# DeepFM inference: embedding lookups, factorization-machine term, two hidden layers, sigmoid

A Trainium2 kernel in raw Bass, and a series of changes to it. Each change is traced through the code, then its result is given.

The kernel scores 2048 rows in four blocks of 512. For the first seven fields it picks embedding rows by matmul: VectorE and ScalarE build gate tiles from the index codes, TensorE multiplies them with split high and low tables into the PSUM tensors `cand[0]` and `cand[1]`, and VectorE selects, sums and squares the result with ScalarE over 28 jobs. The other fields are gathered row by row from the table by GpSimd into a ring of three `rows` buffers, and reduced into `g_sum` and `g_sq`. TensorE then folds both parts into `bank_a` and `bank_b`, and the dense layers and the sigmoid follow per block, with the last block split so that its final tile can come late. Each engine runs its own program, and explicit semaphores such as `gates_used`, `sq_summed`, `reduced` and `x_made` order all shared buffers.

## The inputs

The reference program's inputs, by name, type and shape:

~~~text
r_ds_input: float32 [2048, 13]
r_sp_input: int32 [2048, 26]
L0_rec_emb_tables: float32 [26, 12500, 32]
L0_rec_lin_tables: float32 [26, 12500, 1]
L0_rec_lin_w: float32 [1, 13]
L0_rec_lin_b: float32 [1]
L0_rec_w1: float32 [256, 45]
L0_rec_b1: float32 [256]
L0_rec_w2: float32 [128, 256]
L0_rec_b2: float32 [128]
L0_rec_fw: float32 [1, 128]
L0_rec_fb: float32 [1]
~~~

## The kernel

This version passes the check below.

~~~python
import concourse.bass as bass
from concourse import mybir
from contextlib import ExitStack
def build_deep_fm(nc, dense_rows, sparse, cols, table, tabs, w1x, w2t, b2c, fwc, wlx, out):
    fp32 = mybir.dt.float32
    bf16 = mybir.dt.bfloat16
    f32r = mybir.dt.float32r
    i32 = mybir.dt.int32
    ALU = mybir.AluOpType
    ACT = mybir.ActivationFunctionType
    AX = mybir.AxisListType
    P = 128
    X, B = dense_rows.shape[0] + 33, dense_rows.shape[1]
    TILES = B // P
    F = sparse.shape[1] // TILES
    CATS = table.shape[0] // F
    W = table.shape[1]
    E = W - 1
    H1 = w1x.shape[1]
    H2 = w2t.shape[1]
    HC = H1 // P
    MMF = tabs.shape[0]
    GF = F - MMF
    J, PARTS, CW, CHUNKS = 11, 3, 11, 9
    M = J * CW + 1
    TW = CHUNKS * PARTS * M
    assert tabs.shape[2] == TW
    TB = 4
    N = TB * P
    BLOCKS = TILES // TB
    RING = 3
    SLOTS = 16
    R = MMF * TILES
    VALUE = [-4, -3, -2, -1, 1, 2, 3, 4, 5]
    ORDER = [1, 2, 3, 0, 8, 4, 5, 6, 7]
    DVE_GATES = 3
    ENDS = 2
    ACT_GATES = CHUNKS - DVE_GATES
    MIDDLE = ACT_GATES - ENDS
    PIECES = 3
    PC = CHUNKS // PIECES
    LO, VAL, SUB = range(3)
    JOBS = [(f, b) for f in range(MMF - 2) for b in range(BLOCKS)]
    FULL = len(JOBS)
    JOBS += [(MMF - 2, 0), (MMF - 2, 1), (MMF - 1, 0), (MMF - 1, 1),
             (MMF - 2, 2), (MMF - 1, 2), (MMF - 2, 3), (MMF - 1, 3)]
    NJ = len(JOBS)
    LAST_OF = [JOBS.index((MMF - 1, b)) for b in range(BLOCKS)]
    CASTS = {}
    for f in range(1, MMF - 1):
        for g in range(PIECES):
            CASTS[(f - 1) * BLOCKS + g] = [(f, g)]
    CASTS[FULL] = [(MMF - 1, 0), (MMF - 1, 1)]
    CASTS[FULL + 1] = [(MMF - 1, 2)]
    TILE_AT = {}
    for t in range(12):
        TILE_AT[2 * t + 2] = t
    TILE_AT[25], TILE_AT[26], TILE_AT[27] = 12, 13, 14
    LAST = TILES - 1
    SPLIT = GF - 4
    FOLD_AFTER = {FULL + 3: 0, FULL + 4: 1, FULL + 6: 2}
    LAYERS_IN = {FULL + 4: 0, FULL + 5: 1, FULL + 7: 2}
    COLS = [slice(0, N)] * 3 + [slice(0, N - P), slice(N - P, N)]
    BLOCK = [0, 1, 2, 3, 3]
    codes_dram = nc.dram_tensor("codes_dram", (3, R, P), bf16).ap()
    ctx = ExitStack()
    with ctx:
        def sb(name, shape, dt=fp32):
            return ctx.enter_context(nc.sbuf_tensor(name, shape, dt))
        def pb(name, shape, dt=fp32):
            return ctx.enter_context(nc.psum_tensor(name, shape, dt))
        def sem(name):
            return ctx.enter_context(nc.semaphore(name))
        field_base = sb("field_base", [P, F], i32)
        idx_raw = sb("idx_raw", [P, TILES * F], i32)
        idx_wrap = sb("idx_wrap", [P, TILES * F], i32)
        row_idx = sb("row_idx", [P, TILES * F], i32)
        rows = [sb(f"rows{k}", [P, GF * W]) for k in range(RING)]
        squares = sb("squares", [P, GF * E])
        g_sum = sb("g_sum", [P, TILES + 1, W])
        g_sq = sb("g_sq", [P, TILES + 1, E])
        col_raw = sb("col_raw", [R, P], i32)
        col_wrap = sb("col_wrap", [R, P], i32)
        col_hi = sb("col_hi", [R, P], i32)
        col_chunk = sb("col_chunk", [R, P], i32)
        col_code = sb("col_code", [R, 3, P], bf16)
        codes = [sb(f"codes{k}", [P, 3, N], bf16) for k in range(3)]
        where = [sb(f"where{k}", [P, N], bf16) for k in range(2)]
        all_one = sb("all_one", [P, N], bf16)
        distance = sb("distance", [P, MIDDLE, N], bf16)
        gates = sb("gates", [P, SLOTS, N], f32r)
        bias = sb("bias", [P, ACT_GATES + 1])
        part_i = sb("part_i", [P, 1], i32)
        sub_i = sb("sub_i", [P, 1], i32)
        part_id = sb("part_id", [P, 1])
        sub_id = sb("sub_id", [P, 1])
        stage = sb("stage", [P, TW])
        high = [sb(f"high{k}", [P, CHUNKS, PARTS, M], f32r) for k in range(2)]
        low = [sb(f"low{k}", [P, CHUNKS, PARTS, M], f32r) for k in range(2)]
        picked = sb("picked", [M, PARTS, N])
        acc = sb("acc", [M, BLOCKS, PARTS, N])
        sq_acc = sb("sq_acc", [M, BLOCKS, PARTS, N])
        ident = sb("ident", [P, P])
        fold = sb("fold", [P, PARTS, W])
        fold_part = sb("fold_part", [P, CW])
        xT = sb("xT", [X, B])
        w1_sb = sb("w1_sb", [X, H1])
        w2_sb = sb("w2_sb", [P, HC, H2])
        b2_sb = sb("b2_sb", [H2, 1])
        fw_sb = sb("fw_sb", [H2, 1])
        wl_sb = sb("wl_sb", [X, 1])
        h1 = stage[:, 0:HC * N].rearrange("p (c n) -> p c n", n=N)
        h2 = stage[:, HC * N:(HC + 1) * N]
        sum_sq = stage[0:E, (HC + 1) * N:(HC + 2) * N]
        y = stage[0:1, (HC + 2) * N:(HC + 2) * N + B] if TW >= (HC + 2) * N + B else sb("y", [1, B])
        cand = [pb(f"cand{k}", [P, PARTS, N]) for k in range(2)]
        bank_a = pb("bank_a", [P, N])
        bank_b = pb("bank_b", [P, N])
        TAIL = (cand[0][:, 0, :], cand[0][:, 1, :], cand[0][:, 2, :], cand[1][:, 0, :])
        H1A, H1B, H2P, YP = ([pick] * 3 + [tail] * 2 for pick, tail in zip((bank_a, bank_b, bank_a, bank_b), TAIL))
        idx_in = sem("idx_in")
        cols_in = sem("cols_in")
        weights_in = sem("weights_in")
        stage_in = sem("stage_in")
        first_in = [sem(f"first_in{g}") for g in range(PIECES)]
        codes_out = sem("codes_out")
        codes_in = [sem(f"codes_in{k}") for k in range(3)]
        made_ids = sem("made_ids")
        made_ident = sem("made_ident")
        consts_made = sem("consts_made")
        fold_step = sem("fold_step")
        idx_step = sem("idx_step")
        idx_set = sem("idx_set")
        col_step = sem("col_step")
        high_made = sem("high_made")
        low_made = sem("low_made")
        where_made = sem("where_made")
        distance_made = sem("distance_made")
        dve_gates = sem("dve_gates")
        act_gates = sem("act_gates")
        gates_used = sem("gates_used")
        cand_free = sem("cand_free")
        summed = sem("summed")
        picked_squared = sem("picked_squared")
        sq_summed = sem("sq_summed")
        gathered = [sem(f"gathered{k}") for k in range(RING)]
        gathered_end = sem("gathered_end")
        squared = sem("squared")
        reduced = sem("reduced")
        folded = sem("folded")
        sums_squared = sem("sums_squared")
        x_made = sem("x_made")
        h1_done = sem("h1_done")
        h1_made = sem("h1_made")
        h2_done = sem("h2_done")
        h2_made = sem("h2_made")
        y_done = sem("y_done")
        y_made = sem("y_made")
        stored = sem("stored")
        block = ctx.enter_context(nc.Block())
        @block.sync
        def _(sp):
            sp.dma_start(idx_raw[:, :], sparse).then_inc(idx_in, 16)
            sp.dma_start(col_raw[:, :], cols).then_inc(cols_in, 16)
            S = TW // PIECES
            for g in range(PIECES):
                sp.dma_start(stage[:, g * S:(g + 1) * S], tabs[0, :, g * S:(g + 1) * S]).then_inc(first_in[g], 16)
            sp.dma_start(xT[W:X, :], dense_rows).then_inc(weights_in, 16)
            sp.dma_start(w1_sb[:, :], w1x).then_inc(weights_in, 16)
            sp.dma_start(w2_sb[:, :, :], w2t.rearrange("(c p) n -> p c n", p=P)).then_inc(weights_in, 16)
            sp.dma_start(b2_sb[:, :], b2c).then_inc(weights_in, 16)
            sp.dma_start(fw_sb[:, :], fwc).then_inc(weights_in, 16)
            sp.dma_start(wl_sb[:, :], wlx).then_inc(weights_in, 16)
            sp.wait_ge(col_step, 11)
            sp.dma_start(codes_dram.rearrange("q r p -> r q p"), col_code[:, :, :]).then_inc(codes_out, 16)
            sp.wait_ge(codes_out, 16)
            def load_codes(j):
                f, b = JOBS[j]
                src = codes_dram[:, f * TILES + b * TB:f * TILES + (b + 1) * TB, :].rearrange("q t p -> q (t p)")
                sp.dma_start(codes[j % 3][:, :, :], src.unsqueeze(0).broadcast_to([P, 3, N])
                             ).then_inc(codes_in[j % 3], 16)
            for j in range(3):
                load_codes(j)
            for f in range(1, MMF):
                sp.wait_ge(low_made, f * PIECES)
                sp.dma_start(stage[:, :], tabs[f, :, :]).then_inc(stage_in, 16)
                for j in range((f - 1) * BLOCKS + 3, min(f * BLOCKS + 3, NJ)):
                    sp.wait_ge(cand_free, j - 2)
                    load_codes(j)
            for j in range((MMF - 1) * BLOCKS + 3, NJ):
                sp.wait_ge(cand_free, j - 2)
                load_codes(j)
            for m in range(BLOCKS + 1):
                sp.wait_ge(y_made, m + 1)
                c = slice(BLOCK[m] * N + COLS[m].start, BLOCK[m] * N + COLS[m].stop)
                sp.dma_start(out[c, :].rearrange("n o -> o n"), y[:, c]).then_inc(stored, 16)
            sp.wait_ge(stored, 16 * (BLOCKS + 1))
        @block.gpsimd
        def _(pool):
            pool.iota(field_base[:, :], pattern=[[CATS, F]], base=0, channel_multiplier=0).then_inc(made_ids, 1)
            pool.iota(part_i[:, :], pattern=[[0, 1]], base=0, channel_multiplier=1).then_inc(made_ids, 1)
            pool.memset(ident[:, :], 0.0).then_inc(made_ident, 1)
            pool.wait_ge(made_ident, 1)
            pool.affine_select(out=ident[:, :], in_=ident[:, :], compare_op=ALU.not_equal, fill=1.0,
                               base=0, pattern=[[-1, P]], channel_multiplier=1).then_inc(made_ident, 1)
            for t in range(TILES):
                if t < 2:
                    pool.wait_ge(idx_set, t + 1)
                if t >= RING:
                    pool.wait_ge(reduced, 2 * (t - RING + 1))
                pool.nop(nofuse=True)
                for g in range(GF):
                    at = t * F + MMF + g
                    pool.indirect_dma_start(
                        out=rows[t % RING][:, g * W:(g + 1) * W], out_offset=None, in_=table[:, :],
                        in_offset=bass.IndirectOffsetOnAxis(ap=row_idx[:, at:at + 1], axis=0),
                    ).then_inc(gathered_end if t == LAST and g >= SPLIT else gathered[t % RING], 16)
        @block.vector
        def _(dve):
            def table_rows(step, t0, t1):
                c = slice(t0 * F, t1 * F)
                nc.vector.tensor_scalar(idx_wrap[:, c], idx_raw[:, c], 0, CATS, ALU.is_lt,
                                        ALU.mult).then_inc(idx_step, 1)
                dve.wait_ge(idx_step, step + 1)
                nc.vector.scalar_tensor_tensor(idx_wrap[:, c], idx_raw[:, c], CATS - 1, idx_wrap[:, c], ALU.min,
                                               ALU.add).then_inc(idx_step, 1)
                dve.wait_ge(idx_step, step + 2)
                nc.vector.scalar_tensor_tensor(
                    row_idx[:, c].rearrange("p (t f) -> p t f", f=F), idx_wrap[:, c].rearrange("p (t f) -> p t f", f=F),
                    0, field_base[:, :].unsqueeze(1).broadcast_to([P, t1 - t0, F]), ALU.max, ALU.add).then_inc(idx_set, 1)
            def make_where(j):
                dve.wait_ge(codes_in[j % 3], 16 * (j // 3 + 1))
                if j >= 2:
                    dve.wait_ge(act_gates, (j - 1) * ACT_GATES)
                nc.vector.scalar_tensor_tensor(where[j % 2][:, :], codes[j % 3][:, LO, :], part_id[:, 0:1],
                                               codes[j % 3][:, VAL, :], ALU.is_equal, ALU.mult).then_inc(where_made, 1)
            def make_gates(j):
                dve.wait_ge(where_made, j + 1)
                for k in range(DVE_GATES):
                    g = j * CHUNKS + k
                    if g >= SLOTS:
                        dve.wait_ge(gates_used, g - SLOTS + 1)
                    nc.vector.scalar_tensor_tensor(gates[:, g % SLOTS, :], where[j % 2][:, :], float(VALUE[ORDER[k]]),
                                                   all_one[:, :], ALU.is_equal, ALU.mult).then_inc(dve_gates, 1)
            def low_piece(f, g):
                dve.wait_ge(high_made, f * PIECES + g + 1)
                c = slice(g * PC, (g + 1) * PC)
                s = slice(g * PC * PARTS * M, (g + 1) * PC * PARTS * M)
                nc.vector.tensor_tensor(low[f % 2][:, c, :, :].rearrange("p c q m -> p (c q m)"), stage[:, s],
                                        high[f % 2][:, c, :, :].rearrange("p c q m -> p (c q m)"),
                                        ALU.subtract).then_inc(low_made, 1)
            def pick(j):
                f, b = JOBS[j]
                into = acc[:, b, :, :] if f == 0 else picked[:, :, :]
                dve.wait_ge(gates_used, (j + 1) * CHUNKS)
                if j > BLOCKS:
                    dve.wait_ge(sq_summed, j - BLOCKS)
                nc.vector.scalar_tensor_tensor(
                    into, codes[j % 3][0:M, SUB, :].unsqueeze(1).broadcast_to([M, PARTS, N]), sub_id[0:M, 0:1],
                    cand[j % 2][0:M, :, :], ALU.is_equal, ALU.mult).then_inc(cand_free, 1)
                if f > 0:
                    dve.wait_ge(cand_free, j + 1)
                    nc.vector.tensor_tensor(acc[:, b, :, :], acc[:, b, :, :], picked[:, :, :],
                                            ALU.add).then_inc(summed, 1)
            def add_squares(j):
                f, b = JOBS[j]
                dve.wait_ge(picked_squared, j + 1)
                if f > 0:
                    nc.vector.tensor_tensor(sq_acc[:, b, :, :], sq_acc[:, b, :, :], picked[:, :, :],
                                            ALU.add).then_inc(sq_summed, 1)
            def sum_rows(t, at, f0, f1):
                nc.vector.tensor_reduce(g_sum[:, at, :], rows[t % RING][:, f0 * W:f1 * W]
                                        .rearrange("p (f w) -> p w f", w=W), AX.X, ALU.add).then_inc(reduced, 1)
                dve.wait_ge(squared, at + 1)
                nc.vector.tensor_reduce(g_sq[:, at, :], squares[:, f0 * E:f1 * E]
                                        .rearrange("p (f e) -> p e f", e=E), AX.X, ALU.add).then_inc(reduced, 1)
            def make_x(m):
                w = COLS[m]
                c = slice(BLOCK[m] * N + w.start, BLOCK[m] * N + w.stop)
                dve.wait_ge(sums_squared, m + 1)
                nc.vector.tensor_tensor(xT[0:E, c], sum_sq[:, w], bank_b[0:E, w], ALU.subtract).then_inc(x_made, 1)
            dve.wait_ge(idx_in, 16)
            dve.wait_ge(made_ids, 1)
            table_rows(0, 0, 1)
            nc.vector.memset(all_one[:, :], 1.0).then_inc(consts_made, 1)
            for k in range(ACT_GATES):
                c = ORDER[DVE_GATES + k]
                nc.vector.memset(bias[:, k:k + 1], (-4.0 if c == 8 else -3.0) if k < ENDS else -float(VALUE[c])
                                 ).then_inc(consts_made, 1)
            nc.vector.memset(bias[:, ACT_GATES:ACT_GATES + 1], 1.0).then_inc(consts_made, 1)
            dve.wait_ge(made_ids, 2)
            nc.vector.tensor_copy(part_id[:, :], part_i[:, :]).then_inc(consts_made, 1)
            nc.vector.tensor_scalar(sub_i[:, :], part_i[:, :], 373, None, ALU.mult).then_inc(consts_made, 1)
            dve.wait_ge(cols_in, 16)
            nc.vector.tensor_scalar(col_wrap[:, :], col_raw[:, :], 0, CATS, ALU.is_lt, ALU.mult).then_inc(col_step, 1)
            dve.wait_ge(col_step, 1)
            nc.vector.scalar_tensor_tensor(col_wrap[:, :], col_raw[:, :], CATS - 1, col_wrap[:, :], ALU.min,
                                           ALU.add).then_inc(col_step, 1)
            dve.wait_ge(col_step, 2)
            nc.vector.tensor_scalar(col_raw[:, :], col_wrap[:, :], 0, None, ALU.max).then_inc(col_step, 1)
            dve.wait_ge(col_step, 3)
            nc.vector.tensor_scalar(col_wrap[:, :], col_raw[:, :], P - 1, None, ALU.bitwise_and).then_inc(col_step, 1)
            nc.vector.tensor_scalar(col_hi[:, :], col_raw[:, :], 7, None, ALU.arith_shift_right).then_inc(col_step, 1)
            dve.wait_ge(col_step, 5)
            nc.vector.tensor_copy(col_code[:, LO, :], col_wrap[:, :]).then_inc(col_step, 1)
            nc.vector.tensor_scalar(col_raw[:, :], col_hi[:, :], 373, None, ALU.mult).then_inc(col_step, 1)
            dve.wait_ge(col_step, 7)
            nc.vector.tensor_scalar(col_chunk[:, :], col_raw[:, :], 12, None, ALU.arith_shift_right).then_inc(col_step, 1)
            dve.wait_ge(col_step, 8)
            nc.vector.scalar_tensor_tensor(col_code[:, SUB, :], col_chunk[:, :], -J, col_hi[:, :], ALU.mult,
                                           ALU.add).then_inc(col_step, 1)
            nc.vector.scalar_tensor_tensor(col_raw[:, :], col_chunk[:, :], 4, col_chunk[:, :], ALU.is_ge,
                                           ALU.add).then_inc(col_step, 1)
            dve.wait_ge(col_step, 10)
            nc.vector.tensor_scalar(col_code[:, VAL, :], col_raw[:, :], 4, None, ALU.subtract).then_inc(col_step, 1)
            table_rows(2, 1, TILES)
            dve.wait_ge(consts_made, ACT_GATES + 4)
            nc.vector.tensor_scalar(sub_i[:, :], sub_i[:, :], 12, None, ALU.arith_shift_right).then_inc(consts_made, 1)
            dve.wait_ge(consts_made, ACT_GATES + 5)
            nc.vector.tensor_copy(sub_id[:, :], sub_i[:, :]).then_inc(consts_made, 1)
            nc.vector.memset(fold[:, :, :], 0.0).then_inc(fold_step, 1)
            dve.wait_ge(made_ident, 2)
            nc.vector.tensor_reduce(fold_part[:, :], ident[:, 0:J * CW].rearrange("p (s j) -> p j s", j=CW), AX.X,
                                    ALU.add).then_inc(fold_step, 1)
            dve.wait_ge(fold_step, 2)
            for q in range(PARTS):
                nc.vector.tensor_copy(fold[:, q, q * CW:(q + 1) * CW], fold_part[:, :]).then_inc(fold_step, 1)
            dve.wait_ge(consts_made, ACT_GATES + 6)
            low_piece(0, 0)
            make_where(0)
            make_gates(0)
            low_piece(0, 1)
            low_piece(0, 2)
            make_where(1)
            dve.wait_ge(weights_in, 16 * 6)
            nc.vector.tensor_scalar(w1_sb[0:E, :], w1_sb[0:E, :], 0.5, None, ALU.mult).then_inc(fold_step, 1)
            for j in range(NJ):
                if j + 1 < NJ:
                    make_gates(j + 1)
                pick(j)
                if j + 2 < NJ:
                    make_where(j + 2)
                for f, g in CASTS.get(j, ()):
                    low_piece(f, g)
                if j in TILE_AT:
                    t = TILE_AT[j]
                    dve.wait_ge(gathered[t % RING], (t // RING + 1) * 16 * GF)
                    sum_rows(t, t, 0, GF)
                add_squares(j)
                if j in FOLD_AFTER:
                    make_x(FOLD_AFTER[j])
            make_x(BLOCKS - 1)
            dve.wait_ge(gathered[LAST % RING], (LAST // RING) * 16 * GF + 16 * SPLIT)
            sum_rows(LAST, LAST, 0, SPLIT)
            dve.wait_ge(gathered_end, 16 * (GF - SPLIT))
            sum_rows(LAST, LAST + 1, SPLIT, GF)
            make_x(BLOCKS)
        @block.scalar
        def _(act):
            def high_piece(f, g):
                c = slice(g * PC, (g + 1) * PC)
                s = slice(g * PC * PARTS * M, (g + 1) * PC * PARTS * M)
                nc.scalar.copy(high[f % 2][:, c, :, :].rearrange("p c q m -> p (c q m)"), stage[:, s]
                               ).then_inc(high_made, 1)
            def make_gate(j, k):
                g = j * CHUNKS + DVE_GATES + k
                if g >= SLOTS:
                    act.wait_ge(gates_used, g - SLOTS + 1)
                slot = gates[:, g % SLOTS, :]
                if k < ENDS:
                    nc.scalar.activation(slot, where[j % 2][:, :], ACT.Relu, bias=bias[:, k:k + 1],
                                         scale=1.0 if ORDER[DVE_GATES + k] == 8 else -1.0).then_inc(act_gates, 1)
                else:
                    nc.scalar.activation(slot, distance[:, k - ENDS, :], ACT.Relu,
                                         bias=bias[:, ACT_GATES:ACT_GATES + 1], scale=-1.0).then_inc(act_gates, 1)
            def measure(j):
                act.wait_ge(where_made, j + 1)
                if j >= 1:
                    act.wait_ge(act_gates, j * ACT_GATES)
                for k in range(MIDDLE):
                    nc.scalar.activation(distance[:, k, :], where[j % 2][:, :], ACT.Square,
                                         bias=bias[:, ENDS + k:ENDS + k + 1]).then_inc(distance_made, 1)
            def close_gates(j):
                act.wait_ge(distance_made, (j + 1) * MIDDLE)
                for k in range(ENDS, ACT_GATES):
                    make_gate(j, k)
            def open_gates(j):
                measure(j)
                for k in range(ENDS):
                    make_gate(j, k)
            def square_picked(j):
                f, b = JOBS[j]
                if f == 0:
                    act.wait_ge(cand_free, j + 1)
                    nc.scalar.activation(sq_acc[:, b, :, :], acc[:, b, :, :], ACT.Square).then_inc(picked_squared, 1)
                else:
                    act.wait_ge(summed, j + 1 - BLOCKS)
                    nc.scalar.activation(picked[:, :, :], picked[:, :, :], ACT.Square).then_inc(picked_squared, 1)
            def square_rows(t, at, f0, f1):
                if at >= 1:
                    act.wait_ge(reduced, 2 * at)
                nc.scalar.activation(
                    squares[:, f0 * E:f1 * E].rearrange("p (f e) -> p f e", e=E),
                    rows[t % RING][:, f0 * W:f1 * W].rearrange("p (f w) -> p f w", w=W)[:, :, 0:E],
                    ACT.Square).then_inc(squared, 1)
            def square_sums(m):
                w = COLS[m]
                c = slice(BLOCK[m] * N + w.start, BLOCK[m] * N + w.stop)
                act.wait_ge(folded, 2 * m + 2)
                nc.scalar.activation(sum_sq[:, w], bank_a[0:E, w], ACT.Square).then_inc(sums_squared, 1)
                nc.scalar.copy(xT[E:W, c], bank_a[E:W, w]).then_inc(x_made, 1)
            def relu1(m):
                w = COLS[m]
                for c, bank in enumerate((H1A[m], H1B[m])):
                    act.wait_ge(h1_done, m * HC + c + 1)
                    nc.scalar.activation(h1[:, c, w], bank[:, w], ACT.Relu).then_inc(h1_made, 1)
            def relu2(m):
                w = COLS[m]
                act.wait_ge(h2_done, m + 1)
                nc.scalar.activation(h2[:, w], H2P[m][:, w], ACT.Relu, bias=b2_sb[:, 0:1]).then_inc(h2_made, 1)
            def sigmoid(m):
                w = COLS[m]
                c = slice(BLOCK[m] * N + w.start, BLOCK[m] * N + w.stop)
                act.wait_ge(y_done, m + 1)
                nc.scalar.activation(y[:, c], YP[m][0:1, w], ACT.Sigmoid).then_inc(y_made, 1)
            act.wait_ge(first_in[0], 16)
            high_piece(0, 0)
            act.wait_ge(consts_made, ACT_GATES + 6)
            act.wait_ge(first_in[1], 16)
            high_piece(0, 1)
            act.wait_ge(first_in[2], 16)
            high_piece(0, 2)
            open_gates(0)
            close_gates(0)
            act.wait_ge(weights_in, 16 * 6)
            for j in range(NJ):
                if j + 1 < NJ:
                    open_gates(j + 1)
                if j in LAYERS_IN:
                    relu1(LAYERS_IN[j])
                if j + 1 < NJ:
                    close_gates(j + 1)
                if j in LAYERS_IN:
                    relu2(LAYERS_IN[j])
                    sigmoid(LAYERS_IN[j])
                square_picked(j)
                for f, g in CASTS.get(j, ()):
                    if g == 0:
                        act.wait_ge(stage_in, 16 * f)
                        if f >= 2:
                            act.wait_ge(gates_used, (f - 1) * BLOCKS * CHUNKS)
                    high_piece(f, g)
                if j in TILE_AT:
                    t = TILE_AT[j]
                    act.wait_ge(gathered[t % RING], (t // RING + 1) * 16 * GF)
                    square_rows(t, t, 0, GF)
                if j in FOLD_AFTER:
                    square_sums(FOLD_AFTER[j])
            square_sums(BLOCKS - 1)
            relu1(BLOCKS - 1)
            relu2(BLOCKS - 1)
            sigmoid(BLOCKS - 1)
            act.wait_ge(gathered[LAST % RING], (LAST // RING) * 16 * GF + 16 * SPLIT)
            square_rows(LAST, LAST, 0, SPLIT)
            act.wait_ge(gathered_end, 16 * (GF - SPLIT))
            square_rows(LAST, LAST + 1, SPLIT, GF)
            square_sums(BLOCKS)
            relu1(BLOCKS)
            relu2(BLOCKS)
            sigmoid(BLOCKS)
        @block.tensor
        def _(pe):
            def chunk(j, k):
                f, b = JOBS[j]
                g = j * CHUNKS + k
                if k < DVE_GATES:
                    pe.wait_ge(dve_gates, j * DVE_GATES + k + 1)
                else:
                    pe.wait_ge(act_gates, j * ACT_GATES + (k - DVE_GATES) + 1)
                if b == 0 and k % PC == 0:
                    pe.wait_ge(low_made, f * PIECES + k // PC + 1)
                for q in range(PARTS):
                    for s, part in enumerate((high, low)):
                        last = nc.tensor.matmul(cand[j % 2][0:M, q, :], part[f % 2][:, k, q, :], gates[:, g % SLOTS, :],
                                                start=(k == 0 and s == 0), stop=(k == CHUNKS - 1 and s == 1))
                last.then_inc(gates_used, 1)
            def fold_block(m, tiles):
                b, w = BLOCK[m], COLS[m]
                for q in range(PARTS):
                    nc.tensor.matmul(bank_a[0:W, w], fold[0:M, q, :], acc[:, b, q, w], start=(q == 0), stop=False)
                pe.wait_ge(reduced, 2 * (tiles[-1] + 1) - 1)
                fold_tiles(bank_a, g_sum, W, tiles).then_inc(folded, 1)
                if 1 <= m < BLOCKS:
                    pe.wait_ge(y_made, m)
                for q in range(PARTS):
                    nc.tensor.matmul(bank_b[0:E, w], fold[0:M, q, 0:E], sq_acc[:, b, q, w], start=(q == 0), stop=False)
                pe.wait_ge(reduced, 2 * (tiles[-1] + 1))
                fold_tiles(bank_b, g_sq, E, tiles).then_inc(folded, 1)
            def fold_tiles(bank, sums, width, tiles):
                for at in tiles:
                    t = min(at, LAST) % TB
                    last = nc.tensor.matmul(bank[0:width, t * P:(t + 1) * P], sums[:, at, :], ident[:, :],
                                            start=False, stop=(at == tiles[-1]))
                return last
            def layer1(m):
                w = COLS[m]
                c = slice(BLOCK[m] * N + w.start, BLOCK[m] * N + w.stop)
                pe.wait_ge(x_made, 2 * m + 2)
                for k, bank in enumerate((H1A[m], H1B[m])):
                    nc.tensor.matmul(bank[:, w], w1_sb[:, k * P:(k + 1) * P], xT[:, c], start=True,
                                     stop=True).then_inc(h1_done, 1)
            def layer2(m):
                w = COLS[m]
                pe.wait_ge(h1_made, m * HC + HC)
                for k in range(HC):
                    last = nc.tensor.matmul(H2P[m][:, w], w2_sb[:, k, :], h1[:, k, w], start=(k == 0), stop=(k == HC - 1))
                last.then_inc(h2_done, 1)
            def layer3(m):
                w = COLS[m]
                c = slice(BLOCK[m] * N + w.start, BLOCK[m] * N + w.stop)
                nc.tensor.matmul(YP[m][0:1, w], wl_sb[:, :], xT[:, c], start=True, stop=False)
                pe.wait_ge(h2_made, m + 1)
                nc.tensor.matmul(YP[m][0:1, w], fw_sb[:, :], h2[:, w], start=False, stop=True).then_inc(y_done, 1)
            for j in range(NJ):
                if j >= 2:
                    pe.wait_ge(cand_free, j - 1)
                for k in range(CHUNKS):
                    chunk(j, k)
                    if j in LAYERS_IN and k == 3:
                        layer1(LAYERS_IN[j])
                    if j in LAYERS_IN and k == 5:
                        layer2(LAYERS_IN[j])
                    if j in LAYERS_IN and k == 7:
                        layer3(LAYERS_IN[j])
                if j == 0:
                    pe.wait_ge(weights_in, 16 * 6)
                    pe.wait_ge(fold_step, 6)
                if j in FOLD_AFTER:
                    b = FOLD_AFTER[j]
                    pe.wait_ge(sq_summed, LAST_OF[b] + 1 - BLOCKS)
                    fold_block(b, list(range(b * TB, (b + 1) * TB)))
            b = BLOCKS - 1
            pe.wait_ge(sq_summed, NJ - BLOCKS)
            fold_block(b, list(range(b * TB, LAST)))
            pe.wait_ge(cand_free, NJ)
            layer1(b)
            layer2(b)
            layer3(b)
            fold_block(BLOCKS, [LAST, LAST + 1])
            layer1(BLOCKS)
            layer2(BLOCKS)
            pe.wait_ge(y_made, BLOCKS)
            layer3(BLOCKS)
def kernel(r_ds_input, r_sp_input, L0_rec_emb_tables, L0_rec_lin_tables, L0_rec_lin_w, L0_rec_lin_b,
           L0_rec_w1, L0_rec_b1, L0_rec_w2, L0_rec_b2, L0_rec_fw, L0_rec_fb):
    import numpy as np
    import concourse.bacc as bacc
    from concourse.bass_utils import run_bass_kernel_spmd
    ds, sp, emb, lin, lin_w, lin_b, w1, b1, w2, b2, fw, fb = (np.asarray(a) for a in (
        r_ds_input, r_sp_input, L0_rec_emb_tables, L0_rec_lin_tables, L0_rec_lin_w, L0_rec_lin_b,
        L0_rec_w1, L0_rec_b1, L0_rec_w2, L0_rec_b2, L0_rec_fw, L0_rec_fb))
    B = sp.shape[0]
    F, C, E = emb.shape
    H1, H2 = w1.shape[0], w2.shape[0]
    P, M = 128, 7
    J, PARTS, CHUNKS = 11, 3, 9
    ORDER = [1, 2, 3, 0, 8, 4, 5, 6, 7]
    zero = np.zeros((1, H1), w1.dtype)
    one = np.ones((1, 1), w1.dtype)
    both = np.concatenate([emb, lin], axis=2)
    def by_lo(a):
        m, c, w = a.shape
        a = np.concatenate([a, np.zeros((m, CHUNKS * J * P - c, w), a.dtype)], axis=1)
        a = a.reshape(m, CHUNKS, J, P, PARTS, w // PARTS).transpose(0, 3, 1, 4, 2, 5)
        a = a[:, :, ORDER].reshape(m, P, CHUNKS, PARTS, J * (w // PARTS))
        a = np.concatenate([a, np.zeros((m, P, CHUNKS, PARTS, 1), a.dtype)], axis=4)
        return np.ascontiguousarray(a).reshape(m, P, CHUNKS * PARTS * (J * (w // PARTS) + 1))
    arrays = {
        "dense_rows": np.concatenate([np.ascontiguousarray(ds.T), np.ones((2, B), ds.dtype)], axis=0),
        "sparse": np.ascontiguousarray(sp.reshape(B // P, P, F).transpose(1, 0, 2)).reshape(P, (B // P) * F),
        "cols": np.ascontiguousarray(sp[:, :M].T).reshape(M * (B // P), P),
        "table": both.reshape(F * C, E + 1),
        "tabs": by_lo(both[:M]),
        "w1x": np.concatenate([w1.T[:E], zero, w1.T[E:], b1.reshape(1, H1), zero], axis=0),
        "w2t": np.ascontiguousarray(w2.T),
        "b2c": b2.reshape(H2, 1),
        "fwc": fw.reshape(H2, 1),
        "wlx": np.concatenate([zero.reshape(H1, 1)[:E], one, lin_w.T, lin_b.reshape(1, 1), fb.reshape(1, 1)], axis=0),
    }
    nc = bacc.Bacc("TRN2", target_bir_lowering=False, num_devices=1)
    aps = [nc.dram_tensor(n, a.shape, mybir.dt.from_np(a.dtype), kind="ExternalInput").ap()
           for n, a in arrays.items()]
    out = nc.dram_tensor("out", (ds.shape[0], 1), mybir.dt.float32, kind="ExternalOutput").ap()
    build_deep_fm(nc, *aps, out)
    return run_bass_kernel_spmd(nc, [arrays], core_ids=[0]).results[0]["out"]
~~~

## The check

Each version is built for the chip and then run in the instruction-level simulator with its race detector on. The run must end, and the outputs must be finite and agree with the reference within bounds. A version can fail by a data race (a PSUM bank conflict among them), a semaphore race, a deadlock, NaN or inf, wrong values, a read of memory that it has not written, or a refusal by the build. The simulator fills memory that was never written with NaN and refuses most reads of bytes that still belong to an earlier tile.

## Change 1, to the kernel above

~~~diff
--- before.py
+++ after.py
@@ -488,13 +488,11 @@
                 b, w = BLOCK[m], COLS[m]
                 for q in range(PARTS):
                     nc.tensor.matmul(bank_a[0:W, w], fold[0:M, q, :], acc[:, b, q, w], start=(q == 0), stop=False)
-                pe.wait_ge(reduced, 2 * (tiles[-1] + 1) - 1)
                 fold_tiles(bank_a, g_sum, W, tiles).then_inc(folded, 1)
                 if 1 <= m < BLOCKS:
                     pe.wait_ge(y_made, m)
                 for q in range(PARTS):
                     nc.tensor.matmul(bank_b[0:E, w], fold[0:M, q, 0:E], sq_acc[:, b, q, w], start=(q == 0), stop=False)
-                pe.wait_ge(reduced, 2 * (tiles[-1] + 1))
                 fold_tiles(bank_b, g_sq, E, tiles).then_inc(folded, 1)
             def fold_tiles(bank, sums, width, tiles):
                 for at in tiles:
@@ -538,18 +536,20 @@
                 if j in FOLD_AFTER:
                     b = FOLD_AFTER[j]
                     pe.wait_ge(sq_summed, LAST_OF[b] + 1 - BLOCKS)
+                    pe.wait_ge(reduced, 2 * TB * (b + 1))
                     fold_block(b, list(range(b * TB, (b + 1) * TB)))
             b = BLOCKS - 1
             pe.wait_ge(sq_summed, NJ - BLOCKS)
+            pe.wait_ge(reduced, 2 * LAST)
             fold_block(b, list(range(b * TB, LAST)))
             pe.wait_ge(cand_free, NJ)
             layer1(b)
             layer2(b)
             layer3(b)
+            pe.wait_ge(reduced, 2 * (TILES + 1))
             fold_block(BLOCKS, [LAST, LAST + 1])
             layer1(BLOCKS)
             layer2(BLOCKS)
-            pe.wait_ge(y_made, BLOCKS)
             layer3(BLOCKS)
 def kernel(r_ds_input, r_sp_input, L0_rec_emb_tables, L0_rec_lin_tables, L0_rec_lin_w, L0_rec_lin_b,
            L0_rec_w1, L0_rec_b1, L0_rec_w2, L0_rec_b2, L0_rec_fw, L0_rec_fb):
~~~

The change hoists the `reduced` waits out of `fold_block` to its three call sites and drops the `y_made` wait before `layer3(BLOCKS)`. Two things are to be checked: whether `sigmoid(BLOCKS - 1)` has finished reading its `YP` bank before `layer3(BLOCKS)` writes that bank, and whether each hoisted `reduced` count is reachable without work the tensor engine issues only after that wait.

`YP[3]` and `YP[4]` are both `cand[1][:, 0, :]`. `sigmoid(3)` reads columns 0 to 383 of that bank and `layer3(4)` writes columns 384 to 511. The new `pe.wait_ge(reduced, 2 * (TILES + 1))` asks for 34. The 34th increment is the `g_sq` reduce of `sum_rows(LAST, LAST + 1, SPLIT, GF)`, which first waits `squared` at 17. ScalarE issues that 17th square after `sigmoid(BLOCKS - 1)`, and the Trainium skill's page "PSUM — Partial Sum Buffer" states that the ScalarE and VectorE queues are strict FIFO. The read is over before TensorE passes the wait.

The hoisted counts are 8, 16, 24, 30 and 34. Tiles 3, 7 and 11 are reduced at `j` = 8, 16 and 24, while their folds follow jobs 23, 24 and 26. Count 30 comes from tile 14 at `j` = 27, which needs job 27's matmuls and `layer3(2)`, both issued earlier. Count 34 needs `make_x(3)` and `sigmoid(3)`, fed by `fold_block(3)` through `layer3(3)`, all above the wait. No circle forms.

Verdict: it passes the check.

Result: the version passed the check.

## Change 2, on top of change 1

~~~diff
--- before.py
+++ after.py
@@ -253,12 +253,13 @@
                 f, b = JOBS[j]
                 into = acc[:, b, :, :] if f == 0 else picked[:, :, :]
                 dve.wait_ge(gates_used, (j + 1) * CHUNKS)
-                if j > BLOCKS:
-                    dve.wait_ge(sq_summed, j - BLOCKS)
                 nc.vector.scalar_tensor_tensor(
                     into, codes[j % 3][0:M, SUB, :].unsqueeze(1).broadcast_to([M, PARTS, N]), sub_id[0:M, 0:1],
                     cand[j % 2][0:M, :, :], ALU.is_equal, ALU.mult).then_inc(cand_free, 1)
-                if f > 0:
+                if f == 0:
+                    dve.wait_ge(cand_free, j + 1)
+                    nc.vector.memset(bias[:, ACT_GATES:ACT_GATES + 1], 1.0).then_inc(summed, 1)
+                else:
                     dve.wait_ge(cand_free, j + 1)
                     nc.vector.tensor_tensor(acc[:, b, :, :], acc[:, b, :, :], picked[:, :, :],
                                             ALU.add).then_inc(summed, 1)
@@ -375,8 +376,6 @@
                                          bias=bias[:, ACT_GATES:ACT_GATES + 1], scale=-1.0).then_inc(act_gates, 1)
             def measure(j):
                 act.wait_ge(where_made, j + 1)
-                if j >= 1:
-                    act.wait_ge(act_gates, j * ACT_GATES)
                 for k in range(MIDDLE):
                     nc.scalar.activation(distance[:, k, :], where[j % 2][:, :], ACT.Square,
                                          bias=bias[:, ENDS + k:ENDS + k + 1]).then_inc(distance_made, 1)
@@ -390,11 +389,10 @@
                     make_gate(j, k)
             def square_picked(j):
                 f, b = JOBS[j]
+                act.wait_ge(summed, j + 1)
                 if f == 0:
-                    act.wait_ge(cand_free, j + 1)
                     nc.scalar.activation(sq_acc[:, b, :, :], acc[:, b, :, :], ACT.Square).then_inc(picked_squared, 1)
                 else:
-                    act.wait_ge(summed, j + 1 - BLOCKS)
                     nc.scalar.activation(picked[:, :, :], picked[:, :, :], ACT.Square).then_inc(picked_squared, 1)
             def square_rows(t, at, f0, f1):
                 if at >= 1:
@@ -484,15 +482,14 @@
                         last = nc.tensor.matmul(cand[j % 2][0:M, q, :], part[f % 2][:, k, q, :], gates[:, g % SLOTS, :],
                                                 start=(k == 0 and s == 0), stop=(k == CHUNKS - 1 and s == 1))
                 last.then_inc(gates_used, 1)
-            def fold_block(m, tiles):
-                b, w = BLOCK[m], COLS[m]
+            def fold_block(b, m, tiles):
                 for q in range(PARTS):
-                    nc.tensor.matmul(bank_a[0:W, w], fold[0:M, q, :], acc[:, b, q, w], start=(q == 0), stop=False)
+                    nc.tensor.matmul(bank_a[0:W, :], fold[0:M, q, :], acc[:, b, q, :], start=(q == 0), stop=False)
                 fold_tiles(bank_a, g_sum, W, tiles).then_inc(folded, 1)
-                if 1 <= m < BLOCKS:
+                if m >= 1:
                     pe.wait_ge(y_made, m)
                 for q in range(PARTS):
-                    nc.tensor.matmul(bank_b[0:E, w], fold[0:M, q, 0:E], sq_acc[:, b, q, w], start=(q == 0), stop=False)
+                    nc.tensor.matmul(bank_b[0:E, :], fold[0:M, q, 0:E], sq_acc[:, b, q, :], start=(q == 0), stop=False)
                 fold_tiles(bank_b, g_sq, E, tiles).then_inc(folded, 1)
             def fold_tiles(bank, sums, width, tiles):
                 for at in tiles:
@@ -537,17 +534,18 @@
                     b = FOLD_AFTER[j]
                     pe.wait_ge(sq_summed, LAST_OF[b] + 1 - BLOCKS)
                     pe.wait_ge(reduced, 2 * TB * (b + 1))
-                    fold_block(b, list(range(b * TB, (b + 1) * TB)))
+                    fold_block(b, b, list(range(b * TB, (b + 1) * TB)))
             b = BLOCKS - 1
             pe.wait_ge(sq_summed, NJ - BLOCKS)
             pe.wait_ge(reduced, 2 * LAST)
-            fold_block(b, list(range(b * TB, LAST)))
+            fold_block(b, b, list(range(b * TB, LAST)))
             pe.wait_ge(cand_free, NJ)
             layer1(b)
             layer2(b)
             layer3(b)
             pe.wait_ge(reduced, 2 * (TILES + 1))
-            fold_block(BLOCKS, [LAST, LAST + 1])
+            fold_tiles(bank_a, g_sum, W, [LAST, LAST + 1]).then_inc(folded, 1)
+            fold_tiles(bank_b, g_sq, E, [LAST, LAST + 1]).then_inc(folded, 1)
             layer1(BLOCKS)
             layer2(BLOCKS)
             layer3(BLOCKS)
~~~

The change drops waits in `pick` and `measure`, raises `summed` for first-field jobs through a `bias` memset, and folds block 3's full width once. Two things are to be checked: whether `pick` overwrites `picked` only after the previous job's `add_squares` has read it, and whether the memset of the last `bias` column is ordered against the scalar engine's reads of that column.

For `f > 0`, `add_squares(4)` reads `picked` and `pick(5)` overwrites it. With the `sq_summed` wait gone, `pick(5)` waits only `gates_used` at 54, whose gates do not depend on `add_squares(4)`: that pair is unordered. The memset in `pick(0)` writes the last `bias` column, which `close_gates(1)` reads without waiting `summed`: unordered too, though the value stays 1.0.

Both conflicts need ScalarE to have passed `measure(1)`, and the first break is there. `close_gates(0)` reads `distance` slots 0 to 3 in four `Relu` activations. `measure(1)` then writes `distance[:, 0, :]`. Its only wait is `where_made` at 2, and `make_where(1)` waits for no gate. ScalarE's last wait on its own work is `distance_made` at 4, met by the Squares before those reads. No semaphore orders the write behind the read of slot 0, which is a data race. On a chip this pair should do no harm: three whole `Relu`s separate it, and the Trainium skill's page "ScalarE: Activation LUTs" gives neighbours about 93 ns of overlap.

Verdict: it fails with a data race.

Result: the version failed with a data race.

~~~text
RaceCondition: Single-core race (core 0)
WRITE(distance) without proper synchronization with prior op READ(distance) which is Activation instruction #10, but this WRITE is only synchronized with Activation instructions through #7.
Prior Instruction I-1725 : ACT Activation wait:S[distance_made]>=4 out=[dt.float32r@gates_set+2560:[[8192, 128], [1, 512]]] in=[dt.bfloat16@distance_set:[[2048, 128], [1, 512]], dt.float32@bias_set+6:[[7, 128], [1, 1]], -1, 0] func=ActivationFunctionType.Relu  update:S[act_gates]++1
Current Instruction I-1731 : ACT Activation wait:S[where_made]>=2 out=[dt.bfloat16@distance_set:[[2048, 128], [1, 512]]] in=[dt.bfloat16@where1_set:[[512, 128], [1, 512]], dt.float32@bias_set+2:[[7, 128], [1, 1]], 1, 0] func=ActivationFunctionType.Square  update:S[distance_made]++1
~~~

## Change 3, to the kernel above

~~~diff
--- before.py
+++ after.py
@@ -97,7 +97,6 @@
         stage = sb("stage", [P, TW])
         high = [sb(f"high{k}", [P, CHUNKS, PARTS, M], f32r) for k in range(2)]
         low = [sb(f"low{k}", [P, CHUNKS, PARTS, M], f32r) for k in range(2)]
-        picked = sb("picked", [M, PARTS, N])
         acc = sb("acc", [M, BLOCKS, PARTS, N])
         sq_acc = sb("sq_acc", [M, BLOCKS, PARTS, N])
         ident = sb("ident", [P, P])
@@ -139,7 +138,7 @@
         dve_gates = sem("dve_gates")
         act_gates = sem("act_gates")
         gates_used = sem("gates_used")
-        cand_free = sem("cand_free")
+        picked = sem("picked")
         summed = sem("summed")
         picked_squared = sem("picked_squared")
         sq_summed = sem("sq_summed")
@@ -185,10 +184,10 @@
                 sp.wait_ge(low_made, f * PIECES)
                 sp.dma_start(stage[:, :], tabs[f, :, :]).then_inc(stage_in, 16)
                 for j in range((f - 1) * BLOCKS + 3, min(f * BLOCKS + 3, NJ)):
-                    sp.wait_ge(cand_free, j - 2)
+                    sp.wait_ge(picked, j - 2)
                     load_codes(j)
             for j in range((MMF - 1) * BLOCKS + 3, NJ):
-                sp.wait_ge(cand_free, j - 2)
+                sp.wait_ge(picked, j - 2)
                 load_codes(j)
             for m in range(BLOCKS + 1):
                 sp.wait_ge(y_made, m + 1)
@@ -251,22 +250,20 @@
                                         ALU.subtract).then_inc(low_made, 1)
             def pick(j):
                 f, b = JOBS[j]
-                into = acc[:, b, :, :] if f == 0 else picked[:, :, :]
+                into = acc[:, b, :, :] if f == 0 else cand[j % 2][0:M, :, :]
                 dve.wait_ge(gates_used, (j + 1) * CHUNKS)
-                if j > BLOCKS:
-                    dve.wait_ge(sq_summed, j - BLOCKS)
                 nc.vector.scalar_tensor_tensor(
                     into, codes[j % 3][0:M, SUB, :].unsqueeze(1).broadcast_to([M, PARTS, N]), sub_id[0:M, 0:1],
-                    cand[j % 2][0:M, :, :], ALU.is_equal, ALU.mult).then_inc(cand_free, 1)
+                    cand[j % 2][0:M, :, :], ALU.is_equal, ALU.mult).then_inc(picked, 1)
                 if f > 0:
-                    dve.wait_ge(cand_free, j + 1)
-                    nc.vector.tensor_tensor(acc[:, b, :, :], acc[:, b, :, :], picked[:, :, :],
+                    dve.wait_ge(picked, j + 1)
+                    nc.vector.tensor_tensor(acc[:, b, :, :], acc[:, b, :, :], cand[j % 2][0:M, :, :],
                                             ALU.add).then_inc(summed, 1)
             def add_squares(j):
                 f, b = JOBS[j]
                 dve.wait_ge(picked_squared, j + 1)
                 if f > 0:
-                    nc.vector.tensor_tensor(sq_acc[:, b, :, :], sq_acc[:, b, :, :], picked[:, :, :],
+                    nc.vector.tensor_tensor(sq_acc[:, b, :, :], sq_acc[:, b, :, :], cand[j % 2][0:M, :, :],
                                             ALU.add).then_inc(sq_summed, 1)
             def sum_rows(t, at, f0, f1):
                 nc.vector.tensor_reduce(g_sum[:, at, :], rows[t % RING][:, f0 * W:f1 * W]
@@ -342,11 +339,11 @@
                     make_where(j + 2)
                 for f, g in CASTS.get(j, ()):
                     low_piece(f, g)
+                add_squares(j)
                 if j in TILE_AT:
                     t = TILE_AT[j]
                     dve.wait_ge(gathered[t % RING], (t // RING + 1) * 16 * GF)
                     sum_rows(t, t, 0, GF)
-                add_squares(j)
                 if j in FOLD_AFTER:
                     make_x(FOLD_AFTER[j])
             make_x(BLOCKS - 1)
@@ -391,11 +388,11 @@
             def square_picked(j):
                 f, b = JOBS[j]
                 if f == 0:
-                    act.wait_ge(cand_free, j + 1)
+                    act.wait_ge(picked, j + 1)
                     nc.scalar.activation(sq_acc[:, b, :, :], acc[:, b, :, :], ACT.Square).then_inc(picked_squared, 1)
                 else:
                     act.wait_ge(summed, j + 1 - BLOCKS)
-                    nc.scalar.activation(picked[:, :, :], picked[:, :, :], ACT.Square).then_inc(picked_squared, 1)
+                    nc.scalar.activation(cand[j % 2][0:M, :, :], cand[j % 2][0:M, :, :], ACT.Square).then_inc(picked_squared, 1)
             def square_rows(t, at, f0, f1):
                 if at >= 1:
                     act.wait_ge(reduced, 2 * at)
@@ -522,8 +519,10 @@
                 pe.wait_ge(h2_made, m + 1)
                 nc.tensor.matmul(YP[m][0:1, w], fw_sb[:, :], h2[:, w], start=False, stop=True).then_inc(y_done, 1)
             for j in range(NJ):
-                if j >= 2:
-                    pe.wait_ge(cand_free, j - 1)
+                if 2 <= j < BLOCKS + 2:
+                    pe.wait_ge(picked, j - 1)
+                elif j >= BLOCKS + 2:
+                    pe.wait_ge(sq_summed, j - 1 - BLOCKS)
                 for k in range(CHUNKS):
                     chunk(j, k)
                     if j in LAYERS_IN and k == 3:
@@ -542,7 +541,6 @@
             b = BLOCKS - 1
             pe.wait_ge(sq_summed, NJ - BLOCKS)
             fold_block(b, list(range(b * TB, LAST)))
-            pe.wait_ge(cand_free, NJ)
             layer1(b)
             layer2(b)
             layer3(b)
~~~

The change keeps picked values and their squares in `cand` instead of an SBUF buffer, moves `add_squares` ahead of `sum_rows`, and adjusts the waits. Two things are to be checked: whether the `sq_summed` wait for job `j` covers the last access to `cand[j % 2]` by job `j - 2`, and whether all accesses to `cand` have finished before `layer1(BLOCKS - 1)` writes there.

Jobs 0 to 3 have `f == 0`, so `pick` writes `acc` and only reads `cand`. For `j` from 2 to 5, `picked` at `j - 1` marks the end of `pick(j - 2)`. In later jobs `pick` writes `cand[j % 2]`, the add that raises `summed` reads it, ScalarE squares it in place after `summed`, and `add_squares` reads it last, after `picked_squared`. From job 4 on, each job raises `sq_summed` once, so `add_squares(j - 2)` makes it `j - 5`. The wait `j - 1 - BLOCKS` is that same number: 1 for job 6, 22 for job 27. The wait dropped from `pick` also ordered the updates of `sq_acc`; they stay ordered, because `picked_squared` at `j + 1` reaches back to the add in `pick(j)`, which stands behind `add_squares(j - 1)` in VectorE's queue.

Before `layer1(3)`, `pe.wait_ge(sq_summed, NJ - BLOCKS)` asks for 24, which takes every `add_squares` of jobs 4 to 27. Those of jobs 26 and 27 are the last accesses to `cand[0]` and `cand[1]`, so both are free. With `add_squares` moved ahead of `sum_rows`, the folds stay covered because `fold_block` waits `reduced` itself, at 29 and 30 for tile 14.

Verdict: it passes the check.

Result: the version passed the check.

## Change 4, on top of change 3

~~~diff
--- before.py
+++ after.py
@@ -544,10 +544,10 @@
             layer1(b)
             layer2(b)
             layer3(b)
+            pe.wait_ge(reduced, 2 * (TILES + 1))
             fold_block(BLOCKS, [LAST, LAST + 1])
             layer1(BLOCKS)
             layer2(BLOCKS)
-            pe.wait_ge(y_made, BLOCKS)
             layer3(BLOCKS)
 def kernel(r_ds_input, r_sp_input, L0_rec_emb_tables, L0_rec_lin_tables, L0_rec_lin_w, L0_rec_lin_b,
            L0_rec_w1, L0_rec_b1, L0_rec_w2, L0_rec_b2, L0_rec_fw, L0_rec_fb):
~~~

The change adds a wait for the final `reduced` count before `fold_block(BLOCKS, ...)` and removes the `y_made` wait before `layer3(BLOCKS)`. Two things are to be checked: whether the vector and scalar engines can reach that `reduced` count without anything the tensor engine issues after the wait, and whether `sigmoid(BLOCKS - 1)` has finished reading its `YP` bank before `layer3(BLOCKS)` writes it.

`sum_rows` is called 17 times, for tiles 0 to 14 in the loop and twice for tile 15, and raises `reduced` by two each time: 34 is the full count. After the loop VectorE runs `make_x(3)`, which waits `sums_squared` at 4, from `square_sums(3)`, which waits `folded` at 8, from `fold_block(3)`. The last two `sum_rows` wait `squared` at 16 and 17. ScalarE issues those squares after `sigmoid(3)`, which needs `layer1(3)`, `layer2(3)` and `layer3(3)`. The 17th square also waits `reduced` at 32, given by the `sum_rows` before it. Everything required from TensorE stands above the new wait, so 34 is reached.

`YP[3]` and `YP[4]` name the same bank, `cand[1][:, 0, :]`. `sigmoid(3)` reads columns 0 to 383 and `layer3(4)` writes 384 to 511. The 34th `reduced` follows the 17th `squared`, which lies behind `sigmoid(3)` in ScalarE's strict FIFO queue. `layer1(4)` also waits `x_made` at 10, which includes the copy in `square_sums(4)`, again behind `sigmoid(3)`. The bank has been read before `layer3(4)` writes it.

Verdict: it passes the check.

Result: the version passed the check.
